# A change to a kernel

A Trainium2 kernel in raw Bass. Each change is traced through the code before it is run; then its result is given, and at the end why.

## The inputs

The reference program's inputs, by name, type and shape:

~~~text
L0_attn_x: float32 [1, 4096, 256]
L0_attn_w_in_local: float32 [768, 256]
L0_attn_b_in_local: float32 [768]
L0_attn_w_out_local: float32 [256, 256]
L0_attn_b_out_local: float32 [256]
L0_attn_w_in_global: float32 [768, 256]
L0_attn_b_in_global: float32 [768]
L0_attn_w_out_global: float32 [256, 256]
L0_attn_b_out_global: float32 [256]
L0_ffn_gate_weight: float32 [32, 256]
L0_ffn_e_score_correction_bias: float32 [32]
L0_ffn_experts_gate_up: float32 [32, 256, 256]
L0_ffn_experts_down: float32 [32, 256, 128]
L0_ffn_shared_gate_w: float32 [256, 256]
L0_ffn_shared_up_w: float32 [256, 256]
L0_ffn_shared_down_w: float32 [256, 256]
~~~

## The kernel

This version passes the check below. Parts that the changes do not touch are left out, as marked.

~~~python
from contextlib import ExitStack
import numpy as np
import concourse.bass as bass
from concourse import mybir
F32 = mybir.dt.float32
I32 = mybir.dt.int32
U32 = mybir.dt.uint32
ALU = mybir.AluOpType
ACT = mybir.ActivationFunctionType
X_AXIS = mybir.AxisListType.X
P = 128
D = 256
KC = D // P
T = 4096
NT = T // P
E = 32
I = 128
SI = 256
TOPK = 6
# ... lines 20 to 23 left out
HALF = 0.5
SEG = 64
NSEG = T // SEG
HL, HDL = 8, 32
HG, HDG = 4, 64
EPS = 1e-5
ROW = D + 2 * E
# ... lines 31 to 37 stand in the diff
    if isinstance(value, int) and value <= 0:
        return
    eng.wait_ge(sem, value)
def by_pairs(eng, n, body):
    body(0, 0)
    body(1, 1)
    with eng.Fori(1, n // 2) as pair:
        body(pair * 2, 0)
        body(pair * 2 + 1, 1)
# ... lines 47 to 60 left out
class Steps:
    def __init__(self, eng, sem):
        self.eng, self.sem, self.base, self.n = eng, sem, 0, 0
    def rebase(self, base):
        self.base, self.n = base, 0
    def did(self, ins):
        ins.then_inc(self.sem, 1)
        self.n += 1
    def sync(self):
        self.eng.wait_ge(self.sem, self.base + self.n)
    def then(self, ins):
        self.did(ins)
        self.sync()
def build(nc, x_in, gate_t, gate_bias, wgu_in, wdn_in, wsg_in, wsu_in, wsd_in,
          wi_l, bi_l, wo_l, bo_l, wi_g, bi_g, wo_g, bo_g, out):
    ctx = ExitStack()
    with ctx:
        def sb(name, shape, dt=F32):
            return ctx.enter_context(nc.sbuf_tensor(name, shape, dt))
        def sem(name):
            return ctx.enter_context(nc.semaphore(name))
        rows_dram = nc.dram_tensor("dispatch_rows", [E * CAP, ROW], F32).ap()
        answers_dram = nc.dram_tensor("answers", [T * TOPK, D], F32).ap()
        xnt_dram = nc.dram_tensor("normed_transposed", [NT, P, D], F32).ap()
        wgu = sb("wgu", [P, KC, E * 2 * I])
        wdn = sb("wdn", [P, E * D])
# ... lines 87 to 97 left out
        ident = sb("ident", [P, P])
        ones = sb("ones", [P, P])
        before = sb("before", [P, P])
# ... lines 101 to 103 left out
        iota_e = sb("iota_e", [P, E])
        iota_cap = sb("iota_cap", [P, E])
        iota_thr = sb("iota_thr", [P, E])
        iota_blk = sb("iota_blk", [P, 2])
# ... lines 108 to 127 left out
        mrep = sb("mrep", [P, 2, E + 8 - TOPK])
        slotm = sb("slotm", [P, 2, E])
        nth = sb("nth", [P, 2, E])
        sel = sb("sel", [P, 3, E])
        cw = sb("cw", [P, 2, E])
        csum = sb("csum", [P, 3, 2])
# ... lines 134 to 141 stand in the diff
        rows = blk
        xbt = sb("xbt", [P, 2, D])
        sg = sb("sg", [P, 2, I])
        hb = sb("hb", [P, 2, I])
# ... lines 146 to 171 left out
        diag_twice = flat[:, E * E:E * E + 2 * P].rearrange("p (h b) -> p h b", h=2)
        skip = flat[:, E * E + 2 * P:E * E + 4 * P]
        more_rows = flat[:, E * E + 4 * P:E * E + 4 * P + 4 * ROW].rearrange("p (q r) -> p q r", q=4)
        more_answers = flat[:, 0:4 * D].rearrange("p (q d) -> p q d", q=4)
        def block_rows(q):
            return blk[:, q, :] if q < 4 else more_rows[:, q - 4, :]
        def block_answers(q):
# ... lines 179 to 184 stand in the diff
            v = flat[:, at[0]:at[0] + n]
            at[0] += n
            if len(shape) == 2:
# ... lines 188 to 190 left out
        kt = sb("kt", [P, 2, 2 * P])[:]
        qt = [t[:].rearrange("p j s -> p (j s)").rearrange("p (m n) -> p m n", m=2) for t in (hsh, ssg)]
        ssub = share(HL, SEG)
# ... lines 194 to 209 left out
        vv = sb("vv", [P, 2, D])
# ... lines 211 to 213 left out
        prob = sb("prob", [P, HL, SEG])
# ... lines 215 to 223 left out
        ps = ctx.enter_context(nc.psum_tensor("ps", [P, 8, 512], F32))
# ... lines 225 to 230 left out
        consts = sem("consts")
        vstep = sem("vector_step")
        vpassed = sem("vector_passed")
# ... lines 234 to 239 stand in the diff
                self.xn = s("rt_xn")
                self.xt = s("rt_xt")
                self.xts = s("rt_xts")
                self.store = [s("rt_store0"), s("rt_store1")]
                self.lg = s("rt_lg")
                self.ex = s("rt_ex")
                self.sel = s("rt_sel")
                self.rk = s("rt_rk")
# ... lines 248 to 254 stand in the diff
                    self.sh_sg = s("sh_sg")
                    self.sh_h = s("sh_h")
                    self.sh_d = s("sh_d")
# ... lines 258 to 263 stand in the diff
                s = lambda name: sem(f"{name}_{n}")
                self.cnt = s("tb_diag")
# ... lines 266 to 272 stand in the diff
                self.staged = s("ex_staged")
                self.gu = s("ex_gu")
                self.sg = s("ex_sg")
# ... lines 276 to 282 stand in the diff
                s = lambda name: sem(f"{name}_{n}")
                self.ans = [[s(f"cb_ans{part}_{j}") for j in range(2)] for part in range(2)]
                self.early = s("cb_early")
                self.xs = [s(f"cb_xs{q}") for q in range(2)]
                self.gu = s("cb_gu")
# ... lines 288 to 303 left out
        X = [ExpertSems(n) for n in range(2)]
# ... lines 305 to 359 left out
        def load_experts(sp, p):
# ... lines 361 to 363 left out
            for k in range(2):
                sp.dma_start(rows_dram[bass.ds(p * (2 * CAP) + k * CAP, P), :], padt[:]).then_inc(padded, 16)
            sp.dma_start(wdn[:, bass.ds(p * (2 * D), 2 * D)], wdn_in[:, bass.ds(p * (2 * D), 2 * D)]
                         ).then_inc(ld_exp, 16)
            for c in range(KC):
                part = bass.ds(p * (4 * I), 4 * I)
                sp.dma_start(wgu[:, c, part], wgu_in[c][:, part]).then_inc(ld_exp, 16)
        def sp_route(sp, s, more=None):
# ... lines 372 to 382 left out
            with sp.Fori(1, NT // 2) as p:
                pair(p)
        def sp_experts(sp, r, s):
            sp.wait_ge(s.tab, 1)
            for q in range(4):
# ... lines 388 to 404 stand in the diff
                sp.wait_ge(x.scat[q], 16 * (NB // ANSWERS))
            for i in range(NT):
                j = i % 3
# ... lines 408 to 421 left out
        def sp_combine(sp, x, s):
# ... lines 423 to 434 left out
            for q in range(ANSWERS):
                sp.wait_ge(x.scat[q], 16 * (NB // ANSWERS))
            for i in range(NT):
                load_answers(i)
                p = i // 2
                if i == 1:
                    sp.wait_ge(x.tx, NB)
                    sp.wait_ge(x.pick, 2 * NB)
                    load_pair(8)
                    load_pair(9)
                elif i % 2 and 9 <= p + 1 < NT // 2 - 2:
                    sp.wait_ge(s.gu, p + 1)
# ... lines 447 to 452 left out
        def make_consts(pool):
# ... lines 454 to 462 left out
            pool.affine_select(out=ident[:], in_=ones[:], compare_op=ALU.is_equal, fill=0.0, base=0,
                               pattern=[[-1, P]], channel_multiplier=1).then_inc(consts, 1)
            pool.affine_select(out=before[:], in_=ones[:], compare_op=ALU.is_gt, fill=0.0, base=0,
                               pattern=[[1, P]], channel_multiplier=-1).then_inc(consts, 1)
            for g in range(2):
                st.then(pool.memset(share_of[g * SEG:(g + 1) * SEG, g:g + 1], 1.0 / SEG))
            pool.sem_inc(consts, 1)
            def iota(dst, pattern, first, mul):
                pool.iota(dst, pattern=pattern, base=first, channel_multiplier=mul,
# ... lines 472 to 478 stand in the diff
        N_CONST = 9
        def pool_route_fours(pool, s):
            def pair(p, q0):
                pool.wait_ge(s.slots, p + 1)
                pool.wait_ge(s.rx, p + 1)
                pool.sem_inc(s.take, 1)
                for m in range(2 * TOPK):
                    if m == 4 and pair_exists(p + 2) and not (isinstance(p, int) and p == 0):
                        pool.wait_ge(s.xn, p * 2 + 6)
                        pool.sem_inc(s.take, 1)
                    if m == 8 and pair_exists(p + 1):
                        pool.wait_ge(s.sel, p + 2)
                        pool.sem_inc(s.take, 1)
# ... lines 492 to 496 left out
        def pool_route_paced(pool, s):
            def step_of(i, k):
                return ((a_s, i + 1), (a_o, i), (a_qk, i + 3), (a_out, i), (a_v, i + 2), (a_pt, i + 1))[k]
            def pair(p, q0):
                pool.wait_ge(s.slots, p + 1)
                pool.wait_ge(s.rx, p + 1)
                pool.sem_inc(s.take, 1)
                for t in range(2):
                    i = p * 2 + (6 + t)
                    for k in range(TOPK):
                        if exists(i):
                            event, value = step_of(i, k)
                            if not isinstance(value, int) or value <= NT:
                                pool.wait_ge(event, value)
                                pool.sem_inc(s.take, 1)
# ... lines 512 to 520 left out
        def pool_experts(pool, s):
            with pool.Fori(0, NB // ANSWERS) as g:
                for q in range(ANSWERS):
                    pool.wait_ge(s.y, g * ANSWERS + (q + 1))
                    pool.sem_inc(s.take, 1)
# ... lines 526 to 534 left out
        def pool_combine(pool, s):
            def body(i, j):
                for k, sums in enumerate((two_sums[j][:, 0, :], two_sums[j][:, 1, :], third_sum[j])):
                    pool.wait_ge(s.red, i * 2 + (1 if k < 2 else 2))
                    if k:
                        pool.wait_ge(s.part, i * 3 + k)
                    pool.sem_inc(ppassed, 1)
                    pool.tensor_tensor(xtile(i), xtile(i), sums, ALU.add).then_inc(s.part, 1)
# ... lines 543 to 549 left out
        def mm(out_, lhs, rhs, start=True, stop=True):
            return nc.tensor.matmul(out_, lhs, rhs, start=start, stop=stop)
        def pe_route_t(pe, s, i, q, bank=RT):
# ... lines 553 to 588 left out
        def pe_route(pe, s):
# ... lines 590 to 600 left out
            def body(p, k):
                if isinstance(p, int) and p == 0:
                    pe_route_rk(pe, s, p, VO)
                    pe_shared_gu(pe, s, 1, 1)
                    transposed(1, 1 - k)
                    for t in range(2):
                        pe_shared_dn(pe, s, t, t)
                    gate_up(1)
                    pe.wait_ge(s.rkr, 1)
                    pe_route_rk(pe, s, 1, VO)
                    return
                transposed(p + 1, 1 - k)
                if not (isinstance(p, int) and p == 1):
                    pe.wait_ge(s.rkr, p)
                    pe_route_rk(pe, s, p, VO)
                for t in range(2):
                    pe_shared_dn(pe, s, p * 2 + t, t)
                gate_up(p + 1)
# ... lines 619 to 625 left out
        def pe_table(pe, s):
            pe.wait_ge(s.cnt, 1)
            for k in range(4):
                m = mm(ps[:, 0, k * P:(k + 1) * P], ones[:], diag[:, k, :])
            for h in range(2):
                m = mm(ps[:, 1, h * P:(h + 1) * P], ones[:], diag_twice[:, h, :])
            m.then_inc(s.bc, 1)
        TX, GU, DN = 0, 2, 6
# ... lines 634 to 642 stand in the diff
                b = q % LOADS
                pe.wait_ge(s.ld[b], loaded(s, n, b))
# ... lines 645 to 653 stand in the diff
                        for c in range(KC):
                            g = mm(ps[:, GU + q % 4, half * P:(half + 1) * P],
# ... lines 656 to 670 stand in the diff
        def pe_experts_run(pe, s):
# ... lines 672 to 681 stand in the diff
                if p < 8:
                    pe.wait_ge(s.early, 16 * len(FETCHED))
                elif p < NT // 2 - 1:
                    pe.wait_ge(s.xs[p % 2], 16 * ((p - 8) // 2 + 1))
                positive(pe, s.h, p - 1)
                for k in range(4):
                    for c in range(KC):
                        m = mm(ps[:, 2 * (p % 2) + k // 2, (k % 2) * 2 * P:(k % 2 + 1) * 2 * P].rearrange(
                            "p (i t) -> p i t", i=2), wsgu[:, c, k * P:(k + 1) * P],
                            pair_rows(p)[:, :, c * P:(c + 1) * P], start=(c == 0), stop=(c == KC - 1))
                m.then_inc(s.gu, 1)
            def down(i):
                pe.wait_ge(s.h, i // 2 + 1)
                positive(pe, s.sum, i - 3)
                for c in range(SI // P):
                    at_ = c * 2 * P + (i % 2) * P
# ... lines 698 to 706 left out
        def pe_sum(pe, s):
            def body(i, q):
                j = i % 3
                four = sums_of[j][0]
                pe.wait_ge(s.ans[0][j], 16 * (i // 3 + 1))
                positive(pe, s.sum, i - 3)
                for k in range(4):
                    m = mm(ps[:, q, 0:D], ident[:], four[:, k * D:(k + 1) * D], start=(k == 0), stop=(k == 3))
                m.then_inc(s.four, 1)
# ... lines 716 to 803 left out
        def pe_qk(pe, n, half, done, k, bank=QK):
# ... lines 805 to 823 left out
        def pe_t2(pe, i, bank=T2, at_=AFTER_S):
# ... lines 825 to 830 left out
        def pe_out(pe, i):
            pe.wait_ge(a_ots, i + 1)
            positive(pe, a_x2, i)
            first = isinstance(i, int) and i < 2
# ... lines 835 to 844 left out
        def pe_mix(pe, i, j):
# ... lines 846 to 848 left out
            for g in range(2):
                for r in range(4):
                    for half, bank in enumerate((HD, VO)):
                        keys, at_ = slice(half * SEG, (half + 1) * SEG), g * P + r * HDL
# ... lines 853 to 855 left out
        def pe_attend(pe, i, j, k, between):
            def turn(place):
                if place in between:
                    between[place]()
# ... lines 860 to 901 left out
        def pe_pass_b(pe, s, last_means):
            def body(p, k):
                def first():
                    if pair_exists(p - 2):
                        pe.wait_ge(s.ex, p - 1)
                    pe_route_t(pe, s, p * 2 - 2, 2 * (1 - k))
                def ranks():
                    if pair_exists(p - 2):
                        pe.wait_ge(a_ex, min(p * 2 + 2, NT) if isinstance(p, int) else p * 2 + 2)
                        pe_route_rk(pe, s, p - 2, RK_ATTEND)
                def second():
                    pe_route_lg(pe, s, p * 2 - 2, 2 * (1 - k))
                    pe_route_t(pe, s, p * 2 - 1, 2 * (1 - k) + 1)
                def before_prob():
                    ranks()
                    if pair_exists(p - 1):
                        second()
                odd = {}
                odd["before prob"] = before_prob
                if pair_exists(p - 1):
                    odd["after v"] = first
                    odd["last"] = lambda: pe_route_lg(pe, s, p * 2 - 1, 2 * (1 - k) + 1)
                if pair_exists(p - 3):
                    pe.wait_ge(s.rkr, p - 2)
                if pair_exists(p):
                    even = {}
                    if isinstance(p, int) and p < 2:
                        even, more = beside[2 * p], beside[2 * p + 1]
                        odd = {place: (lambda a=odd.get(place), b=more.get(place): [f() for f in (a, b) if f])
                               for place in ("after scores", "after qk", "after v", "before prob", "last")}
                    pe_attend(pe, p * 2, 0, k, even)
                    pe_attend(pe, p * 2 + 1, 1, k, odd)
                else:
                    if p == NT // 2:
                        pe_mix(pe, NT - 1, 1)
                        pe_out(pe, NT - 1)
                    ranks()
                    if pair_exists(p - 1):
                        first()
                        second()
                        odd["last"]()
            beside = [{"after scores": lambda: pe_t2(pe, 3, EARLY, 0), "after qk": last_means,
                       "before prob": lambda: pe.wait_ge(g_v, 1)},
# ... lines 945 to 949 left out
        def act_route_xt(act, s, i, q, bank=RT):
            j = q % 2
            act.wait_ge(s.xt, i + 1)
# ... lines 953 to 956 left out
            act.copy(xnt[:, j, :], ps[:, bank, 0:D]).then_inc(s.xts, 1)
# ... lines 958 to 962 left out
        def act_route_rows(act, s, p, k):
# ... lines 964 to 966 left out
            act.copy(rows[:, 2 * k:2 * k + 2, 0:D], xn[:, 2 * k:2 * k + 2, :]).then_inc(s.rx, 1)
        def act_route(act, s):
# ... lines 969 to 978 left out
            def body(p, k):
                if isinstance(p, int) and p == 0:
                    act_route_rows(act, s, p, k)
                    shared(p)
                    transposed(p + 1, 1 - k)
                else:
                    shared(p)
                    transposed(p + 1, 1 - k)
                    act_route_rows(act, s, p, k)
# ... lines 988 to 990 left out
            pairs_by_two(act, body, NT // 2)
        def act_experts(act, s):
            def xt_copy(n, j):
                act.wait_ge(s.tx, n + 1)
                positive(act, s.gu, n - 1)
                act.copy(xbt[:, j, :], ps[:, TX + j, 0:D]).then_inc(s.xt, 1)
            expert = [act.alloc_register(f"staged_expert{j}_{s.n}") for j in range(2)]
            def stage(n, j):
# ... lines 999 to 1004 stand in the diff
                positive(act, s.h, n - 1)
# ... lines 1006 to 1013 stand in the diff
            for j in range(2):
                act.reg_load(expert[j], itab[0:1, j:j + 1])
            xt_copy(0, 0)
            stage(0, 0)
            xt_copy(1, 1)
            stage(1, 1)
# ... lines 1020 to 1030 stand in the diff
                positive(act, s.h, p - 1)
                act.activation(pair_ssg[p % 2], ps[:, 2 * (p % 2), :], ACT.Silu).then_inc(s.sg, 1)
        def act_exp_table(act, x):
            act.wait_ge(x.h, NB)
            act.activation(sg[:, 0, 0:1], ones[:, 0:1], ACT.Exp)
        def act_late(act):
            for t in range(2):
                act.copy(late[t][:].rearrange("s (g t) -> s g t", g=2),
                         ident[0:NSEG, 2 * t:2 * t + 2].unsqueeze(2).to_broadcast([NSEG, 2, SEG])
                         ).then_inc(late_s, 1)
        def act_seg_exp(act):
            act.wait_ge(g_v, 4)
            act.activation(seg_sub[0:NSEG, 0:HG, :], seg_sub[0:NSEG, HG:2 * HG, :], ACT.Exp,
                           scale=float(HDG) ** -0.5).then_inc(g_a, 1)
        def act_v(act, i, j):
            act.wait_ge(a_v, i + 1)
            positive(act, a_o, i - 1)
            act.copy(vv[:, j, :], ps[:, VO, V0:V0 + D]).then_inc(a_vs, 1)
        def act_qk(act, p, half, k, bank=QK):
            act.wait_ge(a_qk, p * 2 + 1 + half)
# ... lines 1051 to 1057 left out
        def act_heads(act, i):
            act.wait_ge(a_o, i + 1)
            positive(act, a_out, i)
            act.copy(ot.rearrange("p (c q) -> p c q", c=KC), ps[:, HD:VO + 1, 0:P]).then_inc(a_ots, 1)
# ... lines 1062 to 1064 left out
        def act_xt(act, i, n, bank=T2, at_=AFTER_S):
            act.wait_ge(a_xt, i + 1)
            positive(act, a_v, i - 3)
            act.copy(rows_t(n), ps[:, bank, at_:at_ + D]).then_inc(a_xts, 1)
        def act_prob(act, i):
            act.wait_ge(a_pt, i + 1)
            positive(act, a_o, i)
            act.copy(pt.rearrange("p (g r) q -> p g (r q)", g=2), ps[:, QK:QK + 2, 0:4 * SEG]).then_inc(a_pts, 1)
        def act_attend(act, i, p, j, k, between):
            def turn(place):
                if place in between:
                    between[place]()
# ... lines 1077 to 1082 left out
            for h in range(HL):
                r, c = h % 4, h // 4
                at_ = 2 * r + c
                a = act.activation(ssub[:, at_, :], ps[:, r, c * SEG:(c + 1) * SEG], ACT.Exp,
                                   bias=nmax[:, h:h + 1], scale=float(HDL) ** -0.5,
                                   accum_out=psum_[:, at_:at_ + 1])
# ... lines 1089 to 1098 left out
        def act_pass_b(act, s):
            def body(p, k):
                even, odd = {}, {}
                if isinstance(p, int) and p == 1:
                    even["first"] = lambda: act_seg_exp(act)
                if pair_exists(p - 2):
                    even["first"] = lambda: act_route_ex(act, s, p - 2)
                if pair_exists(p - 1):
                    odd["after v"] = lambda: act_route_xt(act, s, p * 2 - 2, 2 * (1 - k))
                def last():
                    if pair_exists(p - 1):
                        act_route_xt(act, s, p * 2 - 1, 2 * (1 - k) + 1)
                    if pair_exists(p - 2):
                        act_route_rows(act, s, p - 2, k)
                odd["last"] = last
                if pair_exists(p):
                    act_attend(act, p * 2, p, 0, k, even)
                    act_attend(act, p * 2 + 1, p, 1, k, odd)
                else:
                    act_route_ex(act, s, p - 2)
                    if p == NT // 2:
                        act_prob(act, NT - 1)
                        act_heads(act, NT - 1)
                        for t in range(2):
                            act_route_xt(act, s, p * 2 - 2 + t, 2 * (1 - k) + t)
                    act_route_rows(act, s, p - 2, k)
# ... lines 1125 to 1134 left out
        def inverse_root(st, var, y, a, b, steps=3):
# ... lines 1136 to 1152 left out
        def v_statistics(v, st, i, n, steps=3, at=0):
# ... lines 1154 to 1162 left out
            which = slice(at, at + n)
# ... lines 1164 to 1236 left out
        def v_pairs(v, st, body, last, steps, rest=2):
# ... lines 1238 to 1250 left out
        def v_route(v, st, s):
# ... lines 1252 to 1255 left out
            def hidden(p):
                for t in range(2):
                    v.wait_ge(s.sh_sg, p * 2 + t + 1)
                    positive(v, s.sh_d, p * 2 + t - 1)
                    v.tensor_tensor(hsh[:, t, :], ssg[:, t, :], ps[:, SHARED_GU + t, SI:2 * SI],
                                    ALU.mult).then_inc(s.sh_h, 1)
            def add_shared(p):
                for t in range(2):
                    v.wait_ge(s.sh_d, p * 2 + t + 1)
                    v.scalar_tensor_tensor(out=xtile(p * 2 + t), in0=ps[:, SHARED_DN + t, 0:D], scalar=HALF,
                                           in1=xtile(p * 2 + t), op0=ALU.mult, op1=ALU.add).then_inc(s.sh_x, 1)
            def body(p, k):
                if isinstance(p, int) and p == 0:
                    v_norm(v, s, 1, 1, 2)
                    v_route_groups(v, st, s, 0)
                    v_route_six(v, st, s, 0)
                    v_route_weights(v, st, s, 0, 0)
                    v_route_ranks(v, st, s, 0, VO)
                    v_route_slots(v, st, s, 0, 0)
                    hidden(0)
                    v.wait_ge(ld_x[1], 16)
                    statistics(2)
                    v_norm(v, s, 2, 0, 0)
                    v_route_groups(v, st, s, 1)
                    v_route_six(v, st, s, 1)
                    v_route_weights(v, st, s, 1, 1)
                    v_route_ranks(v, st, s, 1, VO)
                    v_route_slots(v, st, s, 1, 1)
                    add_shared(0)
                    return
                if isinstance(p, int) and p == 1:
                    hidden(1)
                    add_shared(1)
                    v.wait_ge(ld_x[2], 16)
                    return
                if pair_exists(p + 1):
                    v_norm(v, s, p + 1, 1 - k, 2 - 2 * k)
                v_route_groups(v, st, s, p)
                v_route_six(v, st, s, p)
                hidden(p)
                v_route_ranks(v, st, s, p, VO)
                v_route_weights(v, st, s, p, k)
                v_route_slots(v, st, s, p, k)
                add_shared(p)
                if k == 0:
                    statistics(p + 2)
            v.wait_ge(ld_x[0], 16)
            v_statistics(v, st, 0, 2)
            v_norm(v, s, 0, 0, 0)
# ... lines 1305 to 1345 stand in the diff
            start = st.base + st.n
            st.rebase(start)
            def pick(n, q):
                b = q % LOADS
                v.wait_ge(s.ld[b], loaded(s, n, b))
                positive(v, s.pick, n * 2)
                positive(v, s.y, n - 3)
                for k, (col, out_) in enumerate(((COL_W, wcol), (COL_DEST, dcol))):
                    v.scalar_tensor_tensor(
                        out=picked[:, k, :], in0=iota_e[:], scalar=etab[:, bass.ds(n, 1)],
                        in1=block_rows(b)[:, col:col + E], op0=ALU.is_equal, op1=ALU.mult,
                        accum_out=out_[:, q:q + 1]).then_inc(s.pick, 1)
            def step(n, q, m=None):
                j = q % 2
                if m is None or n < NB:
                    v.wait_ge(s.sg, n + 1)
                    positive(v, s.d, n - 1)
                    v.tensor_tensor(hb[:, j, :], ps[:, GU + q % 4, P:2 * P], sg[:, j, :], ALU.mult).then_inc(s.h, 1)
                if m is None or n >= 2:
                    at_, k = (q + 6) % 8, (q + 6) % 8 % ANSWERS
# ... lines 1366 to 1368 left out
                    st.did(v.tensor_tensor(didx[:, k:k + 1], dcol[:, at_:at_ + 1], skip[:, bass.ds(n - 2, 1)], ALU.add))
                    v.wait_ge(s.d, n - 1)
                    v.wait_ge(s.pick, n * 2 - 2)
                    v.tensor_scalar(block_answers(k), ps[:, DN + j, 0:D], wcol[:, at_:at_ + 1], None, ALU.mult).then_inc(s.y, 1)
                    st.sync()
                if m is None or n + 2 < NB:
                    pick(n + 2, (q + 2) % 8)
            pick(0, 0)
            pick(1, 1)
            for n in range(16):
                step(n, n % 8, m=0)
            with v.Fori(2, NB // 8 - 1) as g:
                for q in range(8):
                    st.rebase(g * 8 + (start + q - 2))
                    step(g * 8 + q, q)
            st.rebase(start + NB - 8 - 2)
            for n in range(NB - 8, NB + 2):
                step(n, n % 8, m=0)
        def v_sum(v, st, s):
            def own(i):
                v.wait_ge(s.pair, i + 1)
                v.tensor_tensor(xtile(i), sums_of[i % 3][1][:, 0:D], xtile(i), ALU.add).then_inc(s.own, 1)
            def stats_of(i):
# ... lines 1392 to 1394 left out
                st.did(v.bn_stats(stats[:], xtile(i)))
# ... lines 1396 to 1399 left out
            def roots(g, turn):
# ... lines 1401 to 1405 left out
                else:
                    newton(st, rstd4[:], a, b, 1)
                    if turn == 3:
# ... lines 1409 to 1413 left out
                        v.scalar_tensor_tensor(out=minus_mean[:, four, :], in0=share_rstd[:, four, :], scalar=-1.0,
                                               in1=mv[:, four, 0:1].to_broadcast([P, 4, 2]),
                                               op0=ALU.mult, op1=ALU.mult).then_inc(m_w, 1)
            def final(i, q):
                v.wait_ge(s.own, i + 1)
                v.wait_ge(s.four, i + 1)
                v.tensor_tensor(xtile(i), ps[:, q, 0:D], xtile(i), ALU.add).then_inc(s.sum, 1)
            def body(g, q):
                i = g * 4 + q
                done, turn = (g - 1, q - 1) if q else (g - 2, 3)
                if exists(i):
                    if exists(i - 2):
                        stats_of(i - 2)
                    own(i)
                    if i in (12, 14):
                        v_xn2(v, (i - 12) // 2)
                    if exists(i - 2):
                        finish_stats((q + 2) % 4)
                    if exists(i - 1):
                        final(i - 1, (q + 3) % 4)
                elif i == NT:
                    v_xn2(v, 2)
                    stats_of(NT - 2)
                    finish_stats(2)
                if 0 <= done < NT // 4:
                    roots(done, turn)
                if i == NT:
                    final(NT - 1, 3)
                    v_xn2(v, 3)
                    stats_of(NT - 1)
                    finish_stats(3)
# ... lines 1445 to 1538 left out
        def v_attend(v, st, i, between):
            def turn(place):
                if place in between:
                    between[place]()
# ... lines 1543 to 1560 left out
        def v_pass_b(v, st, s, last_roots):
            def body(p, k):
                even, odd = {}, {}
# ... lines 1564 to 1619 left out
        def _(sp):
# ... lines 1621 to 1633 left out
        def _(pool):
# ... lines 1635 to 1642 left out
        def _(pe):
# ... lines 1644 to 1656 left out
        def _(act):
# ... lines 1658 to 1667 left out
        def _(v):
# ... lines 1669 to 1709 left out
~~~

## The check

Each version is built for the chip and then run in the instruction-level simulator with its race detector on. The run must end, and the outputs must be finite and agree with the reference within bounds. A version can fail by a data race, a semaphore race, a deadlock, NaN or inf, wrong values, a read of memory that it has not written, or a refusal by the build. The simulator fills memory that was never written with NaN and refuses most reads of bytes that still belong to an earlier tile.

## Change 1, to the kernel above

~~~diff
--- before.py
+++ after.py
@@ -31,7 +31,9 @@
 COL_W, COL_DEST = D, D + E
 CAP = P + T
 NOWHERE = 2 * T * TOPK
-NB = 224
+WHOLE = T * TOPK // P
+MIXED = E // 2
+NB = WHOLE + MIXED
 MAGIC = 0x5F3759DF
 FILLER, CHOSEN = -3.0e38, 3.0e38
 def positive(eng, sem, value):
@@ -134,8 +136,10 @@
         slot = sb("slot", [P, 2, E])
         base = sb("base", [P, E])
         idx = sb("idx", [P, 4, 8], I32)
-        tbl = sb("tbl", [P, 6, E])
-        tcol = sb("tcol", [P, 12])
+        tbl = sb("tbl", [P, 8, E])
+        tcol = sb("tcol", [P, 16])
+        lent = sb("lent", [P, E])
+        half_of = sb("half_of", [P, 3])
         etab = sb("etab", [P, 2 * P])
         itab = sb("itab", [1, 4 * P], I32)
         blk = sb("blk", [P, 4, ROW])
@@ -179,6 +183,10 @@
             return yb[:, q, :] if q < 4 else more_answers[:, q - 4, :]
         staged = flat[:, E * E + 4 * P:E * E + 4 * P + 2 * KC * 2 * I].rearrange(
             "p (j c i) -> p j c i", j=2, c=KC)
+        def turned_hidden(j):
+            return kt[:, j, 0:P]
+        def upper_down(k):
+            return vv[:, k, :] if k < 2 else prob[:].rearrange("p h k -> p (h k)")[:, (k - 2) * D:(k - 1) * D]
         at = [0]
         def share(*shape):
             n = int(np.prod(shape))
@@ -234,6 +242,7 @@
         ppassed = sem("pool_passed")
         pstep = sem("pool_step")
         block = ctx.enter_context(nc.Block())
+        taken = sem("pool_taken")
         class RouteSems:
             def __init__(self, n):
                 s = lambda name: sem(f"{name}_{n}")
@@ -248,7 +257,7 @@
                 self.rkr = s("rt_rkr")
                 self.rx = s("rt_rx")
                 self.slots = s("rt_slots")
-                self.take = s("rt_take")
+                self.take = taken
                 self.scat = [s(f"rt_scat{q}") for q in range(4)]
                 if n == 0:
                     self.sh_gu = s("sh_gu")
@@ -258,6 +267,7 @@
                     self.sh_x = s("sh_x")
         LOADS, ANSWERS = 4, 8
         row_loads = [sem(f"ex_ld{q}") for q in range(LOADS)]
+        down_loads = [sem(f"ex_dn{q}") for q in range(4)]
         class ExpertSems:
             def __init__(self, n):
                 self.n = n
@@ -266,7 +276,11 @@
                 self.bc = s("tb_bc")
                 self.tab = s("tb_tab")
                 self.ld = row_loads
-                self.loaded_by_now = n * 16 * (NB // LOADS)
+                self.loaded_by_now = n * 16 * (WHOLE + 2 * MIXED) // LOADS
+                self.dn = down_loads
+                self.downs_by_now = n * 16 * MIXED // 4
+                self.th = s("ex_th")
+                self.ht = s("ex_ht")
                 self.tx = s("ex_tx")
                 self.xt = s("ex_xt")
                 self.pick = s("ex_pick")
@@ -276,7 +290,7 @@
                 self.h = s("ex_h")
                 self.d = s("ex_d")
                 self.y = s("ex_y")
-                self.take = s("ex_take")
+                self.take = taken
                 self.scat = [s(f"ex_scat{q}") for q in range(ANSWERS)]
         class CombineSems:
             def __init__(self, n):
@@ -388,17 +402,54 @@
                 sp.wait_ge(r.scat[q], 16 * TOPK * (NT // 4))
             sp.wait_ge(padded, 16 * E)
             sp.wait_ge(ld_small, N_SMALL)
-            def body(g, peeled):
+            first = [sp.alloc_register(f"first{k}_{s.n}") for k in range(2)]
+            ahead = [sp.alloc_register(f"first_half{k}_{s.n}") for k in range(16)]
+            def fetch(reg, n):
+                sp.reg_load(reg, itab[0:1, bass.ds(n + 2 * P, 1)])
+            def row_of(reg):
+                return sp.snap(reg, min_val=0, max_val=E * CAP - P)
+            def freed(n):
+                positive(sp, s.tx, n - (LOADS - 1))
+                positive(sp, s.pick, n * 2 - (2 * LOADS - 2))
+            def load(n, q, m=None):
+                at_ = row_of(first[q % 2])
+                if m is None or n + 1 < WHOLE:
+                    fetch(first[1 - q % 2], n + 1)
+                freed(n)
+                sp.dma_start(block_rows(q), rows_dram[bass.ds(at_, P), :]).then_inc(s.ld[q], 16)
+            def load_mixed(m):
+                n = WHOLE + m
+                freed(n)
+                for k in range(2):
+                    reg = ahead[(2 * m + k) % 16]
+                    sp.dma_start(block_rows(n % LOADS)[k * SEG:(k + 1) * SEG, :],
+                                 rows_dram[bass.ds(row_of(reg), SEG), :]).then_inc(s.ld[n % LOADS], 16)
+                    if m + 8 < MIXED:
+                        fetch(reg, WHOLE + 2 * (m + 8) + k)
+            upper = sp.alloc_register(f"upper_{s.n}")
+            def load_down(m):
+                n = WHOLE + m
+                sp.reg_load(upper, itab[0:1, bass.ds(WHOLE + 2 * m + 1, 1)])
+                if m >= 4:
+                    sp.wait_ge(s.d, n - 3)
+                e = sp.snap(upper, min_val=0, max_val=E - 1)
+                sp.dma_start(upper_down(n % 4), wdn_in[:, bass.ds(e * D, D)]).then_inc(s.dn[n % 4], 16)
+            fetch(first[0], 0)
+            for n in range(LOADS):
+                load(n, n, m=0)
+            with sp.Fori(1, WHOLE // LOADS - 4) as g:
                 for q in range(LOADS):
-                    n = g * LOADS + q
-                    first = sp.value_load(itab[0:1, bass.ds(n + 2 * P, 1)], min_val=0, max_val=E * CAP - P)
-                    if not peeled:
-                        sp.wait_ge(s.tx, n - (LOADS - 1))
-                        sp.wait_ge(s.pick, n * 2 - (2 * LOADS - 2))
-                    sp.dma_start(block_rows(q), rows_dram[bass.ds(first, P), :]).then_inc(s.ld[q], 16)
-            body(0, True)
-            with sp.Fori(1, NB // LOADS) as g:
-                body(g, False)
+                    load(g * LOADS + q, q)
+            for k, n in enumerate(range(WHOLE - 4 * LOADS, WHOLE)):
+                load(n, n % LOADS, m=0)
+                fetch(ahead[k], WHOLE + k)
+            for m in range(4):
+                load_down(m)
+            for m in range(MIXED + 4):
+                if m < MIXED:
+                    load_mixed(m)
+                if m >= 8:
+                    load_down(m - 4)
         def sp_sum(sp, x, s):
             ans_v = answers_dram.rearrange("(n p k) d -> n p (k d)", p=P, k=TOPK)
             for q in range(ANSWERS):
@@ -472,7 +523,7 @@
                           allow_small_or_imprecise_dtypes=True).then_inc(consts, 1)
             iota(iota_e[:], [[1, E]], 0, 0)
             iota(iota_cap[:], [[CAP, E]], P, 0)
-            iota(iota_thr[:], [[P, E]], 0, 0)
+            iota(iota_thr[:], [[P, E]], SEG, 0)
             iota(iota_blk[:], [[P, 2]], 0, 1)
             iota(tok6[:], [[TOPK * P, NT]], -1, TOPK)
             iota(magic[:], [[0, 1]], MAGIC, 0)
@@ -634,9 +685,12 @@
         def loaded(s, n, b):
             per = 16 // LOADS
             first = s.loaded_by_now
+            if isinstance(n, int) and n >= WHOLE:
+                return first + 16 * (WHOLE // LOADS) + 32 * ((n - WHOLE) // LOADS + 1)
             return first + 16 * (n // LOADS + 1) if isinstance(n, int) else n * per + (first + 16 - per * b)
         def pe_experts(pe, s):
             expert = [pe.alloc_register(f"expert{j}_{s.n}") for j in range(2)]
+            lower = [pe.alloc_register(f"lower_expert{j}_{s.n}") for j in range(3)]
             pe.wait_ge(s.tab, 1)
             pe.wait_ge(ld_exp, 16 * 3 * (NT // 2))
             def tx(n, q):
@@ -645,9 +699,36 @@
                 for c in range(KC):
                     m = pe.transpose(ps[:, TX + q % 2, c * P:(c + 1) * P], block_rows(b)[:, c * P:(c + 1) * P], ident[:])
                 m.then_inc(s.tx, 1)
+            def mixed_gate_up(n):
+                j = n % 2
+                e = pe.snap(lower[n % 3], min_val=0, max_val=E - 1)
+                pe.wait_ge(s.staged, n + 1)
+                pe.wait_ge(s.xt, n + 1)
+                for c in range(KC):
+                    for half, weights in enumerate((wgu[:, c, bass.ds(e * (2 * I), 2 * I)], staged[:, j, c, :])):
+                        g = mm(ps[half * SEG:(half + 1) * SEG, GU + n % 4, 0:2 * I],
+                               xbt[:, j, c * P + half * SEG:c * P + (half + 1) * SEG],
+                               weights, start=(c == 0), stop=(c == KC - 1))
+                g.then_inc(s.gu, 1)
+            def mixed_turn(n):
+                pe.wait_ge(s.h, n + 1)
+                pe.transpose(ps[:, TX + n % 2, D:D + P], hb[:, n % 2, :], ident[:]).then_inc(s.th, 1)
+            def mixed_down(n):
+                e = pe.snap(lower[n % 3], min_val=0, max_val=E - 1)
+                pe.wait_ge(s.ht, n - WHOLE + 1)
+                pe.wait_ge(s.dn[n % 4], s.downs_by_now + 16 * ((n - WHOLE) // 4 + 1))
+                pe.wait_ge(s.y, n - 1)
+                for half, weights in enumerate((wdn[:, bass.ds(e * D, D)], upper_down(n % 4))):
+                    g = mm(ps[half * SEG:(half + 1) * SEG, DN + n % 2, 0:D],
+                           turned_hidden(n % 2)[:, half * SEG:(half + 1) * SEG], weights)
+                g.then_inc(s.d, 1)
+            def mixed_expert(n):
+                pe.reg_load(lower[n % 3], itab[0:1, bass.ds(WHOLE + 2 * (n - WHOLE), 1)])
             def step(n, q, m=None):
                 j = q % 2
-                if m is None or n < NB:
+                if m is not None and WHOLE <= n < NB:
+                    mixed_gate_up(n)
+                elif m is None or n < WHOLE:
                     pe.wait_ge(s.staged, n + 1)
                     pe.wait_ge(s.xt, n + 1)
                     for half in range(2):
@@ -656,15 +737,21 @@
                                    staged[:, j, c, half * I:(half + 1) * I],
                                    xbt[:, j, c * P:(c + 1) * P], start=(c == 0), stop=(c == KC - 1))
                     g.then_inc(s.gu, 1)
-                if m is None or n >= 2:
+                if m is not None and WHOLE <= n - 1 < NB:
+                    mixed_turn(n - 1)
+                if m is not None and n - 2 >= WHOLE:
+                    mixed_down(n - 2)
+                elif m is None or n >= 2:
                     e = pe.snap(expert[j], min_val=0, max_val=E - 1)
                     pe.wait_ge(s.h, n - 1)
                     positive(pe, s.y, n - 3)
                     mm(ps[:, DN + j, 0:D], hb[:, j, :], wdn[:, bass.ds(e * D, D)]).then_inc(s.d, 1)
                 if m is None or n + 2 < NB:
                     tx(n + 2, (q + 2) % 8)
-                if m is None or 1 <= n < NB + 1:
+                if m is None or 1 <= n < WHOLE + 1:
                     pe.reg_load(expert[1 - j], itab[0:1, bass.ds(n - 1, 1)])
+                if m is not None and WHOLE <= n + 1 < NB:
+                    mixed_expert(n + 1)
             tx(0, 0)
             tx(1, 1)
             return step
@@ -672,10 +759,10 @@
             step = pe_experts(pe, s)
             for n in range(8):
                 step(n, n, m=0)
-            with pe.Fori(1, NB // 8 - 1) as g:
+            with pe.Fori(1, WHOLE // 8 - 1) as g:
                 for q in range(8):
                     step(g * 8 + q, q)
-            for n in range(NB - 8, NB + 2):
+            for n in range(WHOLE - 8, NB + 2):
                 step(n, n % 8, m=0)
         def pe_combine(pe, s):
             def gate_up(p):
@@ -999,6 +1086,9 @@
                 e = act.snap(expert[j], min_val=0, max_val=E - 1)
                 positive(act, s.gu, n - 1)
                 act.copy(staged[:, j, :, :], wgu[:, :, bass.ds(e * (2 * I), 2 * I)]).then_inc(s.staged, 1)
+            def turn(n):
+                act.wait_ge(s.th, n - WHOLE + 1)
+                act.copy(turned_hidden(n % 2), ps[:, TX + n % 2, D:D + P]).then_inc(s.ht, 1)
             def step(n, q, m=None):
                 j = q % 2
                 act.wait_ge(s.gu, n + 1)
@@ -1006,8 +1096,13 @@
                 act.activation(sg[:, j, :], ps[:, GU + q, 0:P], ACT.Silu).then_inc(s.sg, 1)
                 if m is None or n + 2 < NB:
                     stage(n + 2, j)
+                if m is not None and WHOLE <= n - 1:
+                    turn(n - 1)
+                if m is None or n + 2 < NB:
                     xt_copy(n + 2, j)
-                if m is None or n + 3 < NB:
+                if m is not None and WHOLE <= n + 3 < NB:
+                    act.reg_load(expert[1 - j], itab[0:1, bass.ds(2 * (n + 3) - WHOLE + 1, 1)])
+                elif m is None or n + 3 < NB:
                     act.reg_load(expert[1 - j], itab[0:1, bass.ds(n + 3, 1)])
             act.wait_ge(s.tab, 1)
             act.wait_ge(ld_exp, 16 * 3 * (NT // 2))
@@ -1020,11 +1115,12 @@
             act.reg_load(expert[0], itab[0:1, 2:3])
             for n in range(4):
                 step(n, n, m=0)
-            with act.Fori(1, NB // 4 - 1) as g:
+            with act.Fori(1, WHOLE // 4 - 1) as g:
                 for q in range(4):
                     step(g * 4 + q, q)
-            for n in range(NB - 4, NB):
+            for n in range(WHOLE - 4, NB):
                 step(n, n % 4, m=0)
+            turn(NB - 1)
         def act_combine(act, s):
             for p in range(NT // 2):
                 act.wait_ge(s.gu, p + 1)
@@ -1305,41 +1401,87 @@
             v_statistics(v, st, 2, 2, at=2)
             v.wait_ge(ld_gate, 32)
             v_pairs(v, st, body, NT // 2, 2 * ROUTE_STEPS + 20)
+        def halves_of_partitions(v, st):
+            odd, upper, nth_ = (tcol[:, k:k + 1] for k in range(3))
+            st.did(v.tensor_reduce(odd, ident[:, SEG:].rearrange("p (m k) -> p k m", k=2)[:, 1, :], X_AXIS, ALU.add))
+            st.did(v.tensor_reduce(upper, ident[:, SEG:], X_AXIS, ALU.add))
+            st.then(v.tensor_scalar(nth_, iota_blk[:, 0:1], -float(SEG), None, ALU.add))
+            st.did(v.tensor_scalar(half_of[:, 2:3], odd, float(SEG), None, ALU.mult))
+            st.then(v.tensor_scalar(half_of[:, 0:1], upper, float(CAP), -float(CAP), ALU.mult, ALU.add))
+            st.did(v.tensor_tensor(half_of[:, 0:1], half_of[:, 0:1], nth_, ALU.add))
+            st.then(v.scalar_tensor_tensor(out=nth_, in0=nth_, scalar=upper, in1=odd, op0=ALU.mult, op1=ALU.add))
+            st.then(v.scalar_tensor_tensor(out=half_of[:, 1:2], in0=nth_, scalar=-HALF, in1=iota_blk[:, 1:2],
+                                           op0=ALU.mult, op1=ALU.add))
         def v_table(v, st, r, s):
+            if s is X[0]:
+                halves_of_partitions(v, st)
             cnt, nb, cum = tbl[:, 0, :], tbl[:, 1, :], tbl[:, 2, :]
+            over, which = tbl[:, 5, :], tbl[:, 6, :]
             st.then(v.tensor_tensor(cnt, base[:], iota_cap[:], ALU.subtract))
             st.then(v.tensor_tensor(cmp_[:], cnt.unsqueeze(2).to_broadcast([P, E, E]),
                                     iota_thr[:].unsqueeze(1).to_broadcast([P, E, E]), ALU.is_gt))
             st.then(v.tensor_reduce(nb, cmp_[:], X_AXIS, ALU.add))
-            st.then(v.tensor_tensor_scan(cum, ones[:, 0:E], nb, 0.0, ALU.mult, ALU.add))
+            st.did(v.tensor_tensor_scan(cum, ones[:, 0:E], nb, 0.0, ALU.mult, ALU.add))
+            st.then(v.scalar_tensor_tensor(out=lent[:], in0=nb, scalar=-float(P), in1=cnt, op0=ALU.mult, op1=ALU.add))
+            st.then(v.tensor_scalar(lent[:], lent[:], 0.0, None, ALU.is_gt))
+            st.then(v.tensor_tensor_scan(over, ones[:, 0:E], lent[:], 0.0, ALU.mult, ALU.add))
+            mixed, left, at_, whole, off = (tcol[:, 8 + k:9 + k] for k in range(5))
+            st.then(v.tensor_scalar(left, cum[:, E - 1:E], -float(WHOLE), 0.0, ALU.add, ALU.max))
+            st.then(v.scalar_tensor_tensor(out=left, in0=left, scalar=-2.0, in1=half_of[:, 0:1], op0=ALU.mult, op1=ALU.add))
+            st.did(v.tensor_scalar(mixed, left, 0.0, None, ALU.is_ge))
+            st.then(v.tensor_tensor(over, over, cum, ALU.subtract))
+            st.then(v.scalar_tensor_tensor(out=which, in0=over, scalar=mixed, in1=cum, op0=ALU.mult, op1=ALU.add))
+            st.then(v.tensor_tensor(at_, left, half_of[:, 1:2], ALU.subtract))
+            st.then(v.scalar_tensor_tensor(out=at_, in0=at_, scalar=mixed, in1=half_of[:, 1:2],
+                                           op0=ALU.mult, op1=ALU.add))
+            st.then(v.tensor_tensor(off, half_of[:, 2:3], mixed, ALU.mult))
             for h in range(2):
                 ge, start = tbl[:, 3, :], tbl[:, 4, :]
-                ecol, scol, fcol = (tcol[:, 3 * h + k:3 * h + k + 1] for k in range(3))
-                lcol = tcol[:, 8 + h:9 + h]
-                st.then(v.tensor_scalar(ge, cum, iota_blk[:, h:h + 1], None, ALU.is_le))
+                ecol, scol, fcol = (tcol[:, k:k + 1] for k in range(3))
+                lcol, tcol_ = tcol[:, 3:4], tcol[:, 4:5]
+                place, ends = (iota_blk[:, 0:1], cum) if h == 0 else (at_, which)
+                st.then(v.tensor_scalar(ge, ends, place, None, ALU.is_le))
                 st.did(v.tensor_reduce(ecol, ge, X_AXIS, ALU.add))
-                st.then(v.tensor_tensor(start, ge, cum, ALU.mult))
+                st.then(v.tensor_tensor(start, ge, ends, ALU.mult))
                 st.then(v.tensor_reduce(scol, start, X_AXIS, ALU.max))
-                st.then(v.tensor_tensor(fcol, iota_blk[:, h:h + 1], scol, ALU.subtract))
+                st.then(v.tensor_tensor(fcol, place, scol, ALU.subtract))
+                if h:
+                    st.then(v.scalar_tensor_tensor(out=start, in0=iota_e[:], scalar=ecol, in1=nb,
+                                                   op0=ALU.is_equal, op1=ALU.mult, accum_out=whole))
+                    st.then(v.scalar_tensor_tensor(out=fcol, in0=whole, scalar=mixed, in1=fcol,
+                                                   op0=ALU.mult, op1=ALU.add))
                 st.then(v.tensor_scalar(fcol, fcol, float(P), None, ALU.mult))
-                st.then(v.tensor_scalar(tcol[:, 6 + h:7 + h], ecol, float(CAP), None, ALU.mult))
-                st.then(v.tensor_tensor(fcol, fcol, tcol[:, 6 + h:7 + h], ALU.add))
+                st.then(v.tensor_scalar(tcol_, ecol, float(CAP), None, ALU.mult))
+                st.then(v.tensor_tensor(fcol, fcol, tcol_, ALU.add))
                 st.then(v.scalar_tensor_tensor(out=start, in0=iota_e[:], scalar=ecol, in1=base[:],
                                                op0=ALU.is_equal, op1=ALU.mult, accum_out=lcol))
                 st.then(v.tensor_scalar(lcol, lcol, -2.0 * P, None, ALU.add))
-                st.did(v.tensor_tensor(tcol[:, 10 + h:11 + h], fcol, lcol, ALU.subtract))
+                if h:
+                    st.then(v.scalar_tensor_tensor(out=lcol, in0=mixed, scalar=float(SEG), in1=lcol,
+                                                   op0=ALU.mult, op1=ALU.add))
+                st.then(v.tensor_tensor(tcol_, fcol, lcol, ALU.subtract))
+                if h:
+                    st.then(v.tensor_tensor(tcol_, tcol_, off, ALU.add))
                 st.then(v.tensor_tensor(fcol, fcol, lcol, ALU.min))
-                st.then(v.tensor_scalar(fcol, fcol, float(P), None, ALU.add))
-                st.then(v.tensor_scalar(fcol, fcol, 0.0, None, ALU.max))
+                st.then(v.tensor_scalar(fcol, fcol, float(P), 0.0, ALU.add, ALU.max))
+                if h:
+                    st.then(v.tensor_tensor(fcol, fcol, half_of[:, 2:3], ALU.add))
+                    st.then(v.tensor_tensor(fcol, fcol, off, ALU.subtract))
                 st.then(v.tensor_scalar(ecol, ecol, float(E - 1), None, ALU.min))
                 st.did(v.tensor_scalar(diag[:, h, :], ident[:], ecol, None, ALU.mult))
                 st.did(v.tensor_scalar(diag[:, 2 + h, :], ident[:], fcol, None, ALU.mult))
-                st.then(v.tensor_scalar(diag_twice[:, h, :], ident[:], tcol[:, 10 + h:11 + h], None, ALU.mult))
+                st.then(v.tensor_scalar(diag_twice[:, h, :], ident[:], tcol_, None, ALU.mult))
             v.sem_inc(s.cnt, 1)
             v.wait_ge(s.bc, 1)
-            st.did(v.tensor_copy(etab[:], ps[:, 0, 0:2 * P]))
-            st.did(v.tensor_scalar(skip, ps[:, 1, 0:2 * P], iota_blk[:, 0:1], float(NOWHERE),
+            st.did(v.tensor_copy(etab[:, 0:WHOLE], ps[:, 0, 0:WHOLE]))
+            st.did(v.tensor_scalar(skip[:, 0:WHOLE], ps[:, 1, 0:WHOLE], iota_blk[:, 0:1], float(NOWHERE),
                                    ALU.is_gt, ALU.mult))
+            for k in range(2):
+                rows_ = slice(k * SEG, (k + 1) * SEG)
+                of_half = lambda bank: ps[rows_, bank, WHOLE:NB + MIXED].rearrange("p (m k) -> p m k", k=2)[:, :, k]
+                st.did(v.tensor_copy(etab[rows_, WHOLE:NB], of_half(0)))
+                st.did(v.tensor_scalar(skip[rows_, WHOLE:NB], of_half(1), iota_blk[rows_, 0:1], float(NOWHERE),
+                                       ALU.is_gt, ALU.mult))
             st.then(v.tensor_copy(itab[:], ps[0:1, 0, :]))
             v.sem_inc(s.tab, 1)
         def v_experts(v, st, s):
~~~

### Trace

1. The hunks in order:
- Constants: `WHOLE = T * TOPK // P` = 192, `MIXED` = 16, `NB` = 208 (was 224).
- SBUF: `tbl` grows to 8 rows and `tcol` to 16; `lent` and `half_of` are new.
- Aliases: `turned_hidden` on `kt`, `upper_down` on `vv` and `prob`.
- Semaphores: one shared `taken`, four `down_loads`, `th`/`ht` per layer, and a new `loaded_by_now`.
- `sp_experts`: register prefetch, half-block loads for mixed blocks, and down-weight loads.
- `iota_thr` base becomes SEG.
- `loaded` gains a branch for integer n >= WHOLE.
- PE: `mixed_gate_up`, `mixed_turn` (bank TX, columns D:D+P), `mixed_down`; loop bounds go by WHOLE.
- ACT: `turn`, new register index, loop bounds by WHOLE.
- Vector: `halves_of_partitions` and a rewritten `v_table`. `v_experts` appears only as the trailing context line.

2. Sizes. `upper_down(0..1)` is 256 columns of `vv`. Slots 2 and 3 are columns 0:256 and 256:512 of `prob`, whose row is 8*64 = 512. `turned_hidden(j)` is 128 of 256 columns of `kt`. SBUF growth is 256 + 16 + 128 + 12 = 412 bytes per partition. The total cannot be formed.

3. Semaphore `taken`. The printed lines only increment it and none waits on it. The semaphore count changes by -4 + 1 + 4 + 4 = +5; the total is left out.

4. SP loads. `load` runs n = 0..3, then `Fori(1, 44)` gives 4..175, then 176..191. `fetch(ahead[k], WHOLE + k)` for k = 0..15 fills the registers for m = 0..7, and `load_mixed(m)` refills with `WHOLE + 2 * (m + 8) + k`. Each mixed block issues two 64-row DMAs, +32 in all. Per slot: 48 * 16 = 768, plus 4 * 32 = 128, gives 896. `loaded_by_now` for n = 1 is 16 * 224 // 4 = 896. The totals agree.

5. Down loads. Can slot reuse overtake the PE? `sp.wait_ge(s.d, n - 3)` for block n means block n-4 has finished its down product, and n-4 had the same slot. PE waits for `downs_by_now + 16 * ((n - WHOLE) // 4 + 1)`: 16 for m = 0..3, 32 for m = 4..7. Closed. For a cycle: at m = 8 SP issues `load_mixed(8)` and then `load_down(4)`, waiting for d >= 193. `mixed_down(192)` needs only `load_down(0)`, issued long before. No cycle shows.

6. Table indices. Columns of `itab` are 0:256 experts and 256:512 first rows. Mixed halves sit at 192 + 2m + k, at most 223. ACT loads `2 * (n + 3) - WHOLE + 1`; for n + 3 = 192 this is 193, the upper half of m = 0. PE's `lower` uses 192 + 2m. SP's `upper` uses 192 + 2m + 1. All agree.

7. PE matmul shapes. The outputs of `mixed_gate_up` start at partitions 0 and 64, so each `start` clears different quadrants, as the Trainium skill's PSUM page defines the zero region. Output width 256 fp32 fits one bank. The operands are legal.

8. The `loaded` function and its callers. PE calls it in `tx(n + 2)`. The PE loop is `Fori(1, WHOLE // 8 - 1)` = g 1..22, so n reaches 183 and tx reaches 185. Every mixed block is reached with an integer n. For n = 192 the value is first + 768 + 32 = first + 800. Right for PE.

9. The Vector engine calls it in `pick`. Its loop is `with v.Fori(2, NB // 8 - 1) as g:`, no line of which is in the diff. NB // 8 = 26, so g runs 2..24 and n = 16..199. `pick(n + 2, (q + 2) % 8)` therefore covers blocks up to 201 with a symbolic n. Is the new branch taken for them? It needs `isinstance(n, int)`, so it is not. The old formula runs: `n * per + (first + 16 - per * b)`.

10. Values for first = 0:
- n = 192, b = 0: 768 + 16 = 784. The two half loads bring ld[0] from 768 to 800. The wait can pass when only 16 of the 32 have arrived.
- n = 196, b = 0: 784 + 16 = 800. Block 192 alone leaves the semaphore at 800, so this wait requires no increment of block 196's load.
- n = 200, b = 0: 800 + 16 = 816, while ld[0] is already 832 once block 196 has landed.
- n = 202 onward is integer (`range(NB - 8, NB + 2)` starts at step 200), giving 768 + 32 * 3 = 864 for b = 2. Right again.

11. Does another wait order the pick after the load? `pick` also waits for its own s.pick and for s.y, both raised by Vector. Step n of Vector waits for s.sg at n + 1 and s.d at n - 1. PE increments gu for block n and d for block n - 2 before it calls `tx(n + 2)`, which contains the correct ld wait. So, for blocks 192 to 199, nothing Vector has seen implies that block n + 2 was loaded. `pick` reads `block_rows(b)[:, col:col + E]` on all 128 partitions, while SP's second DMA writes partitions 64..127 of the same slot. For block 196 both DMAs are unordered with the read. The Trainium skill's DMA page says only the full increment means that all data landed, and that a wait below it may be filled by another DMA in flight. This is a DMA write against a Vector read with no order.

12. The partial wait at 784 can also be viewed as a semaphore ambiguity, since either half's increments may meet it. The wait at 800 for block 196 is different: it is met by increments already past, and leaves a plain unordered access.

13. PSUM bank TX. In step n, `mixed_turn(n - 1)` writes `ps[:, TX + (n-1) % 2, D:D + P]` after h >= n. ACT's step n-1 does the activation (sg), then `stage(n + 1)`, then `turn(n - 2)` where that applies, then `xt_copy(n + 1)`, reading bank TX + (n+1) % 2, the same bank. PE's waits are staged >= n + 1 and xt >= n + 1, the copy of block n only, and h, which of ACT's step n-1 needs only sg. So for n = 193 PE may write bank TX+0 while ACT copies block 194 from it. Columns differ, but the skill's PSUM page calls any two engines on one bank and quadrant a collision. A second unordered pair.

14. ACT's `turn` against PE's next `tx` in that bank: `mixed_down` waits for `ht` of the block before that `tx` is issued. Closed. Hidden reuse: Vector's hb write waits for d >= n - 1, and `mixed_down(n - 2)` follows `mixed_turn(n - 2)` on PE. Closed.

15. `v_table`: `mixed`, `left`, `at_`, `whole`, `off` are tcol 8..12, while the loop uses 0..4. `etab` and `skip` get columns 0:192 whole, and 192:208 per partition half from `WHOLE:NB + MIXED` = 192:224. All are written before `s.tab`. No missing write.

16. Weighing. The picks of blocks 192..201 in the symbolic Vector loop wait for too little, on every schedule from block 196 on; the TX bank overlap is a second access pair without order. Both are unordered accesses to the same memory. A semaphore report at the partial wait of 784 is the main alternative; stale values would be the result if the race detector did not stop the run. The forecast is a data race.

Verdict before the run: it fails with a data race (chance of passing: 4 in 100).

### Result

The version failed with a semaphore race.

~~~text
SemaphoreRace: DVE (I-10414) waits for semaphore $114 ex_ld0 >= 784, which can be met by SP (I-472) (incremented it to 784) and also by SP (I-480) (incremented it to 800): on hardware the wait may pass after either.
~~~

## Trying a fix

Steps 9 and 10 found it: DVE's wait for `ex_ld0 >= 784` is `pick(192)` reached with a symbolic index. SP's increments to 784 and 800 belong to block 192's two half loads. Vector's symbolic loop must end by `WHOLE`, as PE's does.

~~~diff
--- before.py
+++ after.py
@@ -1520,10 +1520,10 @@
             for n in range(16):
                 step(n, n % 8, m=0)
-            with v.Fori(2, NB // 8 - 1) as g:
+            with v.Fori(2, WHOLE // 8 - 1) as g:
                 for q in range(8):
                     st.rebase(g * 8 + (start + q - 2))
                     step(g * 8 + q, q)
-            st.rebase(start + NB - 8 - 2)
-            for n in range(NB - 8, NB + 2):
+            st.rebase(start + WHOLE - 8 - 2)
+            for n in range(WHOLE - 8, NB + 2):
                 step(n, n % 8, m=0)
         def v_sum(v, st, s):
~~~

The symbolic loop now ends at step 183 and pick 185; steps 184 to 209 are integers, so blocks 192 to 207 wait for both halves, 800 for block 192. The step base becomes `start + 182`, matching 182 earlier counted steps. Sixteen more steps are unrolled. The TX bank overlap of step 13 remains: its columns are disjoint, so a check by bytes would pass it, one by bank would not. Mixed-block values are also untested. Chance of passing: 74 in 100.

The patched version failed with a data race.

~~~text
PsumBankConflict: PSUM bank conflict (core 0): PE WRITE(ps) and the earlier Activation READ(ps) both use PSUM bank 0, partitions 0-31, and nothing orders them: the earlier instruction is Activation instruction #680 and engine PE is only synchronized with Activation instructions through #678. Two engines may not access one 2048-byte PSUM bank within the same 32-partition quadrant at the same time, reads included and whether or not their bytes overlap (here partitions 0-127 on Activation and 0-127 on PE): the bank is one single-ported RAM per partition and the hardware does not arbitrate. On trn2 the NEFF runs to completion and NRT reports TRAINIUM_NC_ERROR_TYPE_PSUM_COLLISION (NRT_EXEC_COMPLETED_WITH_ERR, code 1004), a colliding read can return corrupted data and a colliding Activation or DVE write is mostly dropped; measured for every pairing of a PE write, an Activation read or write and a DVE read or write in one block, clean across quadrants and across banks. Order the two with a semaphore wait, or put them on different banks. (neuron-cc's scheduler fences such pairs, in a pass co
~~~

### A second try, on top of the first

The first fault is gone; one that it hid, step 13's overlap, now shows. PE's write and Activation's read #680 share PSUM bank 0, that is `TX`, with nothing ordering them; PE is synchronized only through #678. The message is cut after "in a pass co". The numbers fit ACT's step 192: `sg` copy #678, `stage(194)` #679, `xt_copy(194)` #680. In step 193, `mixed_turn(192)` waits for h >= 193, which Vector raises after that `sg`, so it implies nothing about the later copy. The change set this off by adding `mixed_turn` to a bank that `tx(n + 2)` has already filled. The turn of block n must wait for the copy of block n + 2, `xt >= n + 3`, capped at `NB`. The reverse pair is closed by `mixed_down`'s `ht` wait.

~~~diff
--- before.py
+++ after.py
@@ -713,4 +713,5 @@
             def mixed_turn(n):
                 pe.wait_ge(s.h, n + 1)
+                pe.wait_ge(s.xt, min(n + 3, NB))
                 pe.transpose(ps[:, TX + n % 2, D:D + P], hb[:, n % 2, :], ident[:]).then_inc(s.th, 1)
             def mixed_down(n):
~~~

Every copy of block n + 2 now precedes the turn of block n in that bank. No cycle appears: `xt_copy(n + 2)` in ACT's step n needs `tx(n + 2)` and `gu` at n + 1, and before it `turn(n - 1)`, all issued by PE earlier. At the end the cap asks 208, which `mixed_gate_up(207)` or the turn itself can get. No space is added. Wrong values in mixed blocks, not reached before, remain the main risk. Chance of passing: 80 in 100.

The patched version passed the check.

The run confirms both hunks together, not on a chip; the loop hunk alone had removed the first fault. The patch cures both: picks of mixed blocks require both halves, and the turn follows the last copy from its bank. It gives up the overlap of that copy with the turn. "must wait" is too strong: the message also allows different banks. "`sg` copy" is an activation.

## Why change 1 failed

A wait that counts DMA increments is safe against a further one only if that one is ordered after the wait or after the counted ones; the two half loads of a mixed block, issued with no wait between them, give neither. One DMA per block had kept the symbolic formula exact.

PSUM's rule goes by bank and quadrant, so disjoint columns do not help.

A chip could be harmed too: by the Trainium skill's DMA page, a wait can pass before one DMA has fully landed when another in flight on the same semaphore fills the count (not run).

The trace in hindsight. Steps 9 and 10 found the real cause, including the 784. Step 16 went wrong in its ranking: it put the unordered read of block 196 first, as certain "from block 196 on", and kept the wait at 784 only as an alternative. Block 192 is picked four blocks earlier, and the ambiguous wait stands in front of the read it guards. Step 12 had already said that either half's increments may meet it, which is what a semaphore race is. It was assumed without a test that the later access would be reported first.

Step 13's second fault was real: the first try left it in place and the next run reported it. Its reading that disjoint columns do not help was right, and the forecast for the first try left that open as a question of bytes or banks. Step 4's 896 per slot and step 8's 800 hold.

To carry over. When some blocks begin to arrive as two DMAs on one semaphore, check the wait target in every engine's loop, symbolic and unrolled alike. If nothing orders the two DMAs, a target that the increment of either can meet is a semaphore race, and the read behind the wait may be a data race as well.
